# Two graph attention layers followed by an edge-gated message-passing layer

A Trainium2 kernel in raw Bass, and a series of changes to it. Each change is traced through the code, then its result is given.

The kernel handles 2500 nodes in 20 tiles of 128 and 40000 edges in 320 tiles of 125, and walks the edges in 340 steps, 20 per loop iteration. Each `attention_layer` runs `project_nodes`, `edge_weights` and `sum_messages`; each phase runs in blocks that hold programs for the engines, and semaphore counts order the engines. While the first layer sums messages, the sync engine also loads columns of `onehot_a` again through `restore`, and `share` compares them on VectorE during the second layer's projection. `edge_network` then gathers node rows into the 20 slots of `node`; VectorE gates them, TensorE turns and combines them, ScalarE takes the tanh, and TensorE scatters by a one-hot matmul. VectorE adds each result into `acc`, which is normalised and added to `k.x` at the end.

## The inputs

The reference program's inputs, by name, type and shape:

~~~text
x: float32 [2500, 256]
src: int32 [40000]
dst: int32 [40000]
edge_attr_128: float32 [40000, 128]
edge_attr_64: float32 [40000, 64]
L0_gnn_W1: float32 [256, 256]
L0_gnn_att_src1: float32 [4, 64]
L0_gnn_att_dst1: float32 [4, 64]
L0_gnn_b1: float32 [256]
L0_gnn_W2: float32 [256, 256]
L0_gnn_att_src2: float32 [1, 256]
L0_gnn_att_dst2: float32 [1, 256]
L0_gnn_b2: float32 [256]
L1_gnn_W_node: float32 [256, 128]
L1_gnn_b_node: float32 [128]
L1_gnn_W_edge: float32 [128, 128]
L1_gnn_b_edge: float32 [128]
L1_gnn_W_dist: float32 [64, 128]
L1_gnn_b_dist: float32 [128]
L1_gnn_W_comb: float32 [256, 256]
~~~

## The kernel

This version passes the check below. Parts that the changes do not touch are left out, as marked.

~~~python
from contextlib import ExitStack
import concourse.bass as bass
from concourse import mybir
FP32 = mybir.dt.float32
BF16 = mybir.dt.bfloat16
I32 = mybir.dt.int32
ALU = mybir.AluOpType
ACT = mybir.ActivationFunctionType
AX_X = mybir.AxisListType.X
P = 128
N, E = 2500, 40000
D = 256
HID = 128
DE, DC = 128, 64
NT = (N + P - 1) // P
NPAD = NT * P
NLAST = N - (NT - 1) * P
TE = 125
ET = E // TE
KR = 4
ER = ET // KR
EC = KR * TE
STEPS = ET + NT
VC = 4
VP = STEPS // VC
RING = 20
SUM_LAG = 3
LIST = 10
LOAD = 12
GROUP = 5
PER_ITER = 2 * GROUP
FIRST_PART = ET // 2
ATTRS = 2 * 2 * GROUP * 128
EARLY_A, EARLY_B = 3, 1
NOW_A, NOW_B = 38, 6
NA = 125
NB = N // NA
DIV_SHIFT = 16
DIV_MUL = -(-(1 << DIV_SHIFT) // NB)
NEG = -1.0e38
SKIP = 1 << 20
SLOPE = 0.2
EPS = 1e-5
def bcast(ap, dims):
    return bass.AP(tensor=ap.tensor, offset=ap.offset, ap=[ap.ap[0], *dims])
def backwards(ap):
    step, n = ap.ap[-1]
    return bass.AP(tensor=ap.tensor, offset=ap.offset + step * (n - 1), ap=[*ap.ap[:-1], [-step, n]])
def chain(eng, sem):
    count = [0]
    def link(ins):
        count[0] += 1
        ins.then_inc(sem, 1)
        eng.wait_ge(sem, count[0])
    return link
class Kernel:
    def __init__(self, nc, ctx):
        self.nc, self.ctx = nc, ctx
        self.sems = []
    def sb(self, name, shape, dt=FP32, ctx=None):
        return (ctx or self.ctx).enter_context(self.nc.sbuf_tensor(name, shape, dt))
    def ps(self, name, shape, dt=FP32, ctx=None):
        return (ctx or self.ctx).enter_context(self.nc.psum_tensor(name, shape, dt))
    def sem(self, name):
        self.sems.append(self.nc.alloc_semaphore(name=name))
# ... lines 66 to 70 left out
    def dram(self, name, shape, dt=FP32):
        return self.nc.dram_tensor(name, shape, dt).ap()
def keep_for_all(k):
# ... lines 74 to 105 left out
    k.ones3 = k.sb("ones3", [DC + 1, P], BF16)
def load_a(k, eng, column, n):
    part = k.src_a_row.rearrange("p j -> (p j)")[bass.ds(column, n)]
    return eng.dma_start(k.onehot_a[:, bass.ds(column, n)],
                         bass.AP(tensor=part.tensor, offset=part.offset, ap=[[0, NA], [1, n]]))
# ... lines 111 to 133 left out
def prepare_edges(k, block, tmp, bank, src, dst):
# ... lines 135 to 139 left out
    def sb(name, shape, dt=FP32):
        return k.sb(name, shape, dt, tmp)
# ... lines 142 to 246 left out
    def _(sp):
# ... lines 248 to 261 left out
        for i in range(4):
            load_a(k, sp, i * (E // 4), E // 4).then_inc(a_in[i], 16)
        sp.wait_ge(zero_ready, 1)
        for width, at in ((8, k.spread[4]), (2, k.spread[1])):
# ... lines 266 to 315 left out
    def _(dve):
# ... lines 317 to 375 left out
        dve.wait_ge(tr, 2)
        dve.tensor_copy(next_t[:, :, :], ps_t[:, :, 0:ER]).then_inc(tr_used, 1)
        dve.wait_ge(tr, 4)
        dve.wait_ge(tr_used, 2)
# ... lines 380 to 412 left out
    def masks(dve, v):
        share = bass.ds(v * (ET // NT), ET // NT)
        dve.tensor_tensor(k.mask_b[:, share, :], bcast(k.iota_n[0:TE, 0:NB], [[0, ET // NT], [1, NB]]),
                          bcast(src_bt[:, share], [[1, ET // NT], [0, NB]]), ALU.is_equal)
        part = k.onehot_a[:, bass.ds(v * (E // NT), E // NT)]
        dve.tensor_scalar(part, part, k.part_f[0:NA, :], None, ALU.is_equal)
    def rest():
        block.tensor(rest_tensor)
        block.vector(rest_vector)
        @block.gpsimd
        def _(pool):
            pool.wait_ge(start_ready, 1)
            pool.wait_ge(zero_out, 16 * 10)
    k.tile_idx = tile_idx
    return rest, masks
def at_least(eng, sem, value):
    if not isinstance(value, int) or value > 0:
        eng.wait_ge(sem, value)
def rolled(eng, n, body):
    body(0)
    with eng.Fori(1, n - 1) as it:
        body(it)
    body(n - 1)
def rolled_with(eng, n, upto, body):
    body(0, True)
    with eng.Fori(1, min(upto, n - 1)) as it:
        body(it, True)
    for it in range(upto, n - 1):
        body(it, False)
    body(n - 1, upto >= n)
def step_list(eng, regs, table, i, n):
    eng.load(regs, table[0:1, bass.ds(i, 1), 0:len(regs)].rearrange("a i s -> a (i s)"))
    return [eng.snap(r, min_val=0, max_val=n - 1) for r in regs]
def load_weights(k, block, tmp, bank, x, w1, att_s1, att_d1, b1, w2, att_s2, att_d2, b2, w_node, b_node, w_edge, b_edge,
                 w_dist, b_dist, w_comb):
    nc = k.nc
    H, C = att_s1.shape
    att = k.sb("att", [P, 4, D], FP32, tmp)
    prod = k.sb("att_prod", [P, 2, D], FP32, tmp)
    we = k.sb("w_edge", [DE, HID], FP32, tmp)
    wet = k.sb("w_edge_t", [HID, DE], FP32, tmp)
    wc2 = k.sb("w_comb2", [HID, D], FP32, tmp)
    be = k.sb("b_edge", [HID, 1], FP32, tmp)
# ... lines 456 to 469 left out
    def _(act):
# ... lines 471 to 475 left out
        act.dma_start(k.b2[:, :], everywhere(b2, D)).then_inc(loaded, 16)
        act.dma_start(k.bn[:, :], everywhere(b_node, HID)).then_inc(loaded, 16)
        act.dma_start(k.w_dist[DC:DC + 1, :], b_dist.rearrange("(a n) -> a n", a=1)).then_inc(loaded, 16)
        act.dma_start(be[:, :], b_edge.rearrange("(n a) -> n a", a=1)).then_inc(loaded, 16)
        act.dma_start(k.w1[:, :, 0:D], w1.rearrange("(c p) n -> p c n", p=P)).then_inc(loaded, 16)
        act.dma_start(k.w2[:, :, 0:D], w2.rearrange("(c p) n -> p c n", p=P)).then_inc(loaded, 16)
        act.dma_start(k.wn[:, :, :], w_node.rearrange("(c p) n -> p c n", p=P)).then_inc(loaded, 16)
        act.dma_start(k.w_comb1[:, :], w_comb[0:HID, :]).then_inc(loaded, 16)
        act.dma_start(wc2[:, :], w_comb[HID:2 * HID, :]).then_inc(loaded, 16)
        act.dma_start(we[:, :], w_edge).then_inc(loaded, 16)
        act.dma_start(k.w_dist[0:DC, :], w_dist).then_inc(loaded, 16)
# ... lines 487 to 489 left out
    def fold_tensor(pe):
        pe.wait_ge(loaded, 16 * 19)
        pe.wait_ge(k.tile_idx, 1)
        pe.transpose(pt[:, 0:DE], we[:, :], k.ident[:, :]).then_inc(turned, 1)
        pe.wait_ge(turned_out, 1)
        pe.matmul(pw[:, 0:D], wet[:, :], wc2[:, :], start=True, stop=True)
# ... lines 496 to 498 left out
    def _(dve):
        link = chain(dve, dve_chain)
        links.append(link)
        dve.memset(k.x[:, NT - 1, :], 0.0).then_inc(preset, 1)
        link(dve.memset(k.bias3[:, :], 0.0))
        dve.memset(k.ones3[:, :], 1.0)
    def fold_vector(dve):
        link = links[0]
        dve.wait_ge(loaded, 16 * 19)
        for n, (w, heads) in enumerate(((k.w1, H), (k.w1, H), (k.w2, 1), (k.w2, 1))):
            link(dve.tensor_tensor(prod[:, :, :], w[:, :, 0:D], bcast(att[:, n, :], [[0, 2], [1, D]]), ALU.mult))
            at = D + heads * (n % 2)
            link(dve.tensor_reduce(w[:, :, at:at + heads],
                                   prod[:, :, :].rearrange("p c (h n) -> p c h n", h=heads), AX_X, ALU.add))
        dve.wait_ge(turned, 1)
        dve.tensor_copy(wet[:, :], pt[:, 0:DE]).then_inc(turned_out, 1)
        dve.wait_ge(folded, 1)
# ... lines 516 to 527 left out
def project_nodes(k, name, block, tmp, x_in, sums_in, w, heads, table, table_dram, alpha, bias=None,
# ... lines 529 to 555 left out
    CH = 5
# ... lines 557 to 597 left out
    def _(pool):
        for i in range(NT if heads else 0):
            pool.wait_ge(out_ready, i + 1)
            pool.indirect_dma_start(k.spread[heads], bass.IndirectOffsetOnAxis(ap=k.start_at[:, i:i + 1], axis=0),
                                    alpha[:, i, :], None, bounds_check=E - 1,
                                    oob_is_err=False).then_inc(spread_out, 16)
    @block.sync
    def _(sp):
        view = table_dram.rearrange("(i p) c -> p i c", p=P)
        for i in range(0, NT, CH):
            sp.wait_ge(out_ready, i + CH)
            sp.dma_start(view[:, i:i + CH, :], table[:, i:i + CH, :]).then_inc(stored, 16)
        if heads:
            sp.dma_start(k.alpha_dram[heads].rearrange("(i p) c -> p i c", p=P),
                         alpha[:, :, :]).then_inc(stored, 16)
        sp.wait_ge(stored, 16 * (NT // CH + (1 if heads else 0)))
    @block.scalar
    def _(act):
# ... lines 616 to 619 left out
        def body(it):
            for s in range(2):
                v = 2 * it + s
                if not isinstance(v, int) or v + 1 < NT:
                    relu(v + 1, 1 - s)
                act.wait_ge(h_turned, v + 1)
                at_least(act, projected, v - 1)
                act.activation(ht[:, s, :, :], ps_t[s][:, :, :], ACT.Copy).then_inc(ht_ready, 1)
        def relu(v, s):
            at_least(act, h_turned, v - 1)
# ... lines 630 to 632 left out
        def body_sums(it):
            for s in range(2):
# ... lines 635 to 637 left out
                act.activation(ht[:, s, 0, :], ps_t[s][:, 0, :], ACT.Relu, bias=k.b1[:, 0:1])
                act.activation(ht[:, s, 1, :], ps_t[s][:, 1, :], ACT.Relu, bias=k.b1[:, 1:2]).then_inc(ht_ready, 1)
        if norm:
            relu(0, 0)
        rolled(act, NT // 2, body if norm else body_sums)
    @block.tensor
    def _(pe):
        def turn(v, s):
            pe.wait_ge(h_ready, v + 1)
            at_least(pe, ht_ready, v - 1)
            for c in range(2):
                last = pe.transpose(ps_t[s][:, c, :], h[:, s, c * P:(c + 1) * P], k.ident[:, :])
            last.then_inc(h_turned, 1)
        def project(v, s):
            pe.wait_ge(ht_ready, v + 1)
            at_least(pe, out_ready, v - 1)
            for c in range(2):
                last = pe.matmul(ps_o[s][:, :], ht[:, s, c, :], w[:, c, :], start=c == 0, stop=c == 1)
            last.then_inc(projected, 1)
        turn(0, 0)
        def body(it):
            for s in range(2):
                v = 2 * it + s
                if not isinstance(v, int) or v + 1 < NT:
                    turn(v + 1, 1 - s)
                project(v, s)
        rolled(pe, NT // 2, body)
# ... lines 665 to 690 left out
        def body(it):
            for s in range(2):
                v = 2 * it + s
                if not norm and (not isinstance(v, int) or v + 2 < NT):
                    scale(v + 2, s)
                if alongside:
                    alongside(dve, v)
                keep(v, s)
        rolled(dve, NT // 2, body)
def edge_weights(k, name, H, alpha, table, step_ex, table_dram, rows, kept_now, spread_out):
    nc = k.nc
    W = 2 * H
    G = 400 // (H * NB)
    groups = ET // G
    PICKS = 4
# ... lines 706 to 710 left out
    with outer:
# ... lines 712 to 718 left out
        with inner:
# ... lines 720 to 737 left out
            def _(sp):
                sp.dma_start(tab[:, :, :], alpha_dram[0:N, :].rearrange("(a b) h -> a b h", b=NB)).then_inc(tab_in, 16)
                sp.wait_ge(spread_out, 16 * NT)
                sp.dma_start(sparse, spread.rearrange("(p j) c -> p j c", j=EC)).then_inc(sparse_in, 16)
            @block.vector
            def _(dve):
# ... lines 744 to 750 left out
                def body(it):
                    for s in range(PICKS):
                        g = PICKS * it + s
                        dve.wait_ge(rows_read, g + 1)
                        at_least(dve, summed, g + 1 - PICKS)
                        mask = bcast(k.mask_b[:, bass.ds(g * G, G), :], [[NB, G], [0, H], [1, NB]])
                        dve.tensor_tensor(picked[:, s, :, :, :], ps[s][0:TE, :, :, :], mask, ALU.mult).then_inc(masked, 1)
                        if not isinstance(g, int) or g > 0:
                            add_up(g - 1, (s - 1) % PICKS)
                        if H == 1 and s % 2 == 1 and (not isinstance(g, int) or g + PICKS < groups):
                            stage(g + PICKS, s)
# ... lines 762 to 767 left out
                def add_up(g, s):
                    dve.wait_ge(masked, g + 1)
                    dve.tensor_reduce(as_t[:, bass.ds(g * G, G), :], picked[:, s, :, :, :], AX_X,
                                      ALU.add).then_inc(summed, 1)
                rolled(dve, groups // PICKS, body)
                add_up(groups - 1, PICKS - 1)
            @block.scalar
            def _(act):
                def body(it):
                    for s in range(0, PICKS, 2 if H == 1 else 1):
                        g = PICKS * it + s
                        at_least(act, rows_read, g + 1 - PICKS)
                        act.activation(staged[:, s, 0:G * TE], k.onehot_a[:, bass.ds(g * (G * TE), G * TE)],
                                       ACT.Copy).then_inc(staged_ready, 1)
                rolled(act, groups // PICKS, body)
            @block.gpsimd
            def _(pool):
                pool.memset(staged[:, :, G * TE:], 0.0).then_inc(ends_preset, 1)
                pool.indirect_dma_start(first[:, :], None, alpha_dram,
                                        bass.IndirectOffsetOnAxis(ap=k.row_first[:, :], axis=0)
                                        ).then_inc(first_in, 16)
                for s, n in rows.slot.items():
                    pool.indirect_dma_start(rows.ring[:, n, :], None, table_dram,
                                            bass.IndirectOffsetOnAxis(ap=k.step_src[:, s:s + 1], axis=0)
                                            ).then_inc(rows.ring_ready[n], 16)
                for n in range(kept_now):
                    read = -(-rows.end_column(n + 1) // (G * TE))
                    if H > 1:
                        pool.wait_ge(staged_ready, read)
                    else:
                        pool.wait_ge(staged_ready, (read + 1) // 2)
                        at_least(pool, staged_odd, read // 2)
                    rows.keep(k, pool, table_dram, n)
            @block.tensor
            def _(pe):
                pe.wait_ge(split, 6)
                pe.wait_ge(ends_preset, 1)
                def body(it):
                    for s in range(PICKS):
                        g = PICKS * it + s
                        if H > 1:
                            pe.wait_ge(staged_ready, g + 1)
                        else:
                            pe.wait_ge((staged_ready, staged_odd)[s % 2], PICKS // 2 * it + s // 2 + 1)
                        at_least(pe, masked, g + 1 - PICKS)
                        for j in range(G):
                            for n in range(3):
                                last = pe.matmul(ps[s][:, j, :, :], staged[:, s, j * TE:j * TE + P],
                                                 parts[:, n, :, :], start=n == 0, stop=n == 2)
                        last.then_inc(rows_read, 1)
                rolled(pe, groups // PICKS, body)
        tmp = outer
        F = turns[0:ER, 0, :].rearrange("p (h j) -> p h j", h=H)
# ... lines 821 to 848 left out
        def _(sp):
            sp.wait_ge(max_ready, 1)
            sp.dma_start(max_rev.rearrange("(p j) h -> p j h", j=EC), max_rows[:, :, :]).then_inc(max_out, 16)
            sp.wait_ge(ex_ready, 1)
            to = ex_rows.rearrange("(p c) (h q) -> p h c q", c=KR, h=H)
            for h in range(H):
                sp.dma_start(to[:, h], ex[:, h, :].rearrange("p (c q) -> p c q", c=KR)).then_inc(ex_out, 16)
        @block.gpsimd
        def _(pool):
            for n in range(kept_now, rows.n):
                rows.keep(k, pool, table_dram, n)
            pool.wait_ge(max_preset, 1)
            pool.wait_ge(max_out, 16)
            for i in range(NT):
                pool.indirect_dma_start(node_max[:, i, :], None, max_rev,
                                        bass.IndirectOffsetOnAxis(ap=k.start_rev[:, i:i + 1], axis=0),
                                        bounds_check=E - 1, oob_is_err=False).then_inc(max_in, 16)
            pool.wait_ge(ex_preset, 1)
            pool.wait_ge(ex_out, 16 * H)
            for c in range(VC):
                pool.indirect_dma_start(ex_v[:, c, :, :].rearrange("p h q -> p (h q)"), None, ex_rows,
                                        bass.IndirectOffsetOnAxis(ap=k.step_tile_p[:, c:c + 1], axis=0),
                                        bounds_check=ET - 1, oob_is_err=False).then_inc(ex_in, 16)
        @block.scalar
        def _(act):
            act.wait_ge(score_ready, 1)
            act.activation(ex[:, :, :], score[:, :, :], ACT.Exp).then_inc(ex_ready, 1)
            act.wait_ge(self_ready, 1)
            act.activation(self_x[:, :, :], self_e[:, :, :], ACT.Exp).then_inc(self_done, 1)
        @block.tensor
        def _(pe):
# ... lines 880 to 891 left out
            pe.matmul(small_r[0:H, 0:ER], local[:, 0, :], k.mirror[0:ER, P - ER:P], start=True,
                      stop=True).then_inc(turned, 1)
            pe.wait_ge(turned_used, 1)
            pe.matmul(small_r[0:ER, 128:128 + H], across[:, 0, 0:ER], k.ident[0:H, 0:H], start=True,
                      stop=True).then_inc(turned, 1)
            pe.wait_ge(turned_used, 2)
            pe.matmul(small_r[0:ER, 256:256 + H], k.mirror[0:ER, P - ER:P], carry_r[:, :], start=True,
                      stop=True).then_inc(turned, 1)
            pe.wait_ge(turned_used, 3)
            forward(H - 1)
# ... lines 902 to 915 left out
        def _(dve):
# ... lines 917 to 931 left out
            for h in range(H - 1):
                dve.wait_ge(fwd_ready, h + 1)
                dve.tensor_tensor_scan(F[:, h, :], k.stop[:, :], fwd[h][0:ER, 0:EC], NEG, ALU.add, ALU.max)
            dve.wait_ge(turned, 1)
            link(dve.tensor_tensor_scan(across[:, 0, 1:ER + 1], k.row_stop_rev[0:H, :], small_r[0:H, 0:ER], NEG,
                                        ALU.add, ALU.max))
            dve.sem_inc(turned_used, 1)
            dve.wait_ge(turned, 2)
            dve.tensor_copy(carry_r[:, :], small_r[0:ER, 128:128 + H]).then_inc(turned_used, 1)
            dve.wait_ge(turned, 3)
            link(dve.tensor_copy(carry[:, 0, :], small_r[0:ER, 256:256 + H]))
            dve.sem_inc(turned_used, 1)
# ... lines 944 to 990 left out
def sum_messages(k, name, H, table_dram, acc, step_ex, rows, first_tile, tiles):
    nc = k.nc
    cols = D + H
    SUMS = 4
    LAST = STEPS - 1
    AHEAD = 8
    iters = tiles // PER_ITER
    tmp = ExitStack()
    with tmp:
        def sb(n, shape, dt=FP32):
            return k.sb(name + n, shape, dt, tmp)
# ... lines 1002 to 1029 left out
        block = tmp.enter_context(nc.Block())
        def wait_rows(eng, it, s):
            if s in rows.slot:
                eng.wait_ge(rows.ring_ready[rows.slot[s]], 16 * it + 16)
            elif isinstance(it, int) and it == 0:
                eng.wait_ge(rows.kept_ready, 16 * rows.n)
        @block.sync
        def _(sp):
# ... lines 1038 to 1044 left out
            def store(n, g):
                sp.wait_ge(parts_ready, GROUP * (n + 1))
                at = bass.ds((first_tile + GROUP * n) * P, GROUP * P)
                sp.dma_start(k.parts_dram[at, :].rearrange("(t p) c -> p t c", p=P),
                             parts[:, g, :, :]).then_inc(parts_out[g], 16)
            sp.wait_ge(preset, 3)
            load(0, 0)
# ... lines 1052 to 1054 left out
                             ).then_inc(x_in, 16)
            def body(it):
                for g in range(2):
                    n = 2 * it + g
                    store(n, g)
                    if not isinstance(n, int) or n + 2 < 2 * iters:
                        load(n + 2, g)
                if first_tile == 0 and (not isinstance(it, int) or it > 0):
                    restore(it)
            def restore(it, done=k.a_again):
                sp.wait_ge(msg_ready, RING * it)
                n = len(rows.early) * rows.columns
                load_a(k, sp, (it - 1) * n, n).then_inc(done, 16)
            rolled(sp, iters, body)
            if first_tile == 0:
                for it in range(iters, STEPS // RING):
                    restore(it)
                restore(STEPS // RING, k.a_last)
            for g in range(2):
                sp.wait_ge(parts_out[g], 16 * iters)
            if first_tile > 0:
                sp.wait_ge(x_in, 16)
        @block.scalar
        def _(act):
            def index(v, s, landed):
                act.wait_ge(rows.ring_ready[rows.slot[s]], landed)
                act.activation(idx[:, s:s + 1], k.step_src[:, bass.ds(v, 1)], ACT.Copy).then_inc(idx_ready, 1)
            def copy_turned(u, j):
                act.wait_ge(turned, u + 1)
                at_least(act, parts_made, u - 1)
                act.activation(attrs_t[:, j % 2, :, 0:TE], ps_t[j % 2][:, :, 0:TE], ACT.Copy).then_inc(turned_out, 1)
            def copy_parts(u, j, it):
                act.wait_ge(parts_made, u + 1)
                if j % GROUP == 0:
                    at_least(act, parts_out[j // GROUP], 16 * it)
                act.activation(parts[:, j // GROUP, j % GROUP, :], ps_p[j % 2][:, :], ACT.Copy).then_inc(parts_ready, 1)
            for s in range(AHEAD):
                if s in rows.slot:
                    index(RING + s, s, 16)
            def body(it, with_tiles):
                for s in range(RING):
                    v = RING * it + s
                    to = (s + AHEAD) % RING
                    if to in rows.slot and (not isinstance(v, int) or v + AHEAD + RING <= LAST):
                        index(v + AHEAD + RING, to, 16 * it + 16 * (1 + (s + AHEAD) // RING))
                    u, j = PER_ITER * it + s // 2, s // 2
                    if with_tiles and s % 2 == 0:
                        copy_turned(u, j)
                    elif with_tiles:
                        copy_parts(u, j, it)
# ... lines 1105 to 1110 left out
        def _(pool):
            with pool.Fori(1, STEPS // RING) as it:
                for s, n in rows.slot.items():
                    v = RING * it + s
                    pool.wait_ge(idx_ready, len(rows.slot) * (it - 1) + n + 1)
                    pool.wait_ge(msg_ready if H > 1 else summed, v + 1 - RING)
                    pool.sem_inc(gathers_begun, 1)
                    pool.indirect_dma_start(rows.ring[:, n, :], None, table_dram,
                                            bass.IndirectOffsetOnAxis(ap=idx[:, s:s + 1], axis=0)
                                            ).then_inc(rows.ring_ready[n], 16)
        @block.tensor
        def _(pe):
            pe.wait_ge(preset, 3)
            def turn(u, j, it):
                pe.wait_ge(attrs_in[j // GROUP], 32 * it + 32)
                at_least(pe, turned_out, u - 1)
                for n in range(2):
                    last = pe.transpose(ps_t[j % 2][:, n, 0:TE], attrs[:, j // GROUP, n, j % GROUP, :],
                                        k.ident[0:TE, 0:TE])
                last.then_inc(turned, 1)
            def products(u, j):
                pe.wait_ge(turned_out, u + 1)
# ... lines 1133 to 1138 left out
            def body(it, with_tiles):
                for s in range(RING):
                    v, b = RING * it + s, s % SUMS
                    u, j = PER_ITER * it + s // 2, s // 2
                    if with_tiles and s % 2 == 0:
                        turn(u, j, it)
                    pe.wait_ge(msg_ready, v + 1)
                    if H == 1:
                        wait_rows(pe, it, s)
                    at_least(pe, added, v + 1 - SUMS)
                    pe.matmul(ps[b][:, :], onehot[:, b, :], msg[:, b, :] if H > 1 else rows.of(it, s),
                              start=True, stop=True).then_inc(summed, 1)
                    if with_tiles and s % 2 == 1:
                        products(u, j)
            rolled_with(pe, STEPS // RING, iters, body)
        @block.vector
        def _(dve):
# ... lines 1156 to 1162 left out
            def add(v, b, at):
                dve.wait_ge(summed, v + 1)
                at_least(dve, added, v)
                to = acc[:, at, :].rearrange("p a c -> p (a c)")
                dve.tensor_tensor(to, ps[b][:, :], to, ALU.add).then_inc(added, 1)
            def body(it):
                for s in range(RING):
# ... lines 1170 to 1180 left out
                    else:
                        dve.tensor_scalar(onehot[:, b, :], k.iota_n[0:TE, :], k.step_dst[:, step],
                                          step_ex[:, step, :].rearrange("p a c -> p (a c)"), ALU.is_equal,
                                          ALU.mult).then_inc(msg_ready, 1)
                    if not isinstance(v, int) or v >= SUM_LAG:
                        add(v - SUM_LAG, (s - SUM_LAG) % SUMS, bass.ds(before[s % LIST], 1))
                    if first_tile > 0 and isinstance(v, int) and v >= STEPS - NT:
                        i = v - (STEPS - NT)
                        dve.wait_ge(x_in, 16)
                        dve.tensor_tensor(k.x[:, i, :], k.x[:, i, :], k.b2[:, :], ALU.add)
            rolled(dve, STEPS // RING, body)
            before = step_list(dve, regs[0:SUM_LAG], k.node_tile_before, STEPS // LIST, NT)
            for v in range(STEPS - SUM_LAG, STEPS):
                add(v, v % SUMS, bass.ds(before[v + SUM_LAG - STEPS], 1))
def compare_again(k, restored):
    n = restored // NT
    loads = STEPS // RING
    def share(dve, v):
        if isinstance(v, int) and v == 0:
            dve.wait_ge(k.a_again, 16 * (loads - 1))
        if isinstance(v, int) and v > 1:
            dve.wait_ge(k.a_last, 16)
        part = k.onehot_a[:, bass.ds(v * n, n)]
        dve.tensor_scalar(part, part, k.part_f[0:NA, :], None, ALU.is_equal)
    return share
def attention_layer(k, name, H, x_in, sums_in, w, first_tile, tiles, early, kept_now, inputs=None,
                    alongside=None):
    nc = k.nc
    width = D + H
    outer = ExitStack()
    with outer:
# ... lines 1212 to 1215 left out
        tmp = ExitStack()
        with tmp:
            block = tmp.enter_context(nc.Block())
            finish_edges, masks = None, alongside
            if inputs:
                bank = k.ps("prep_bank", [P, 512], FP32, tmp)
                src, dst, x, *weights = inputs
                fold_weights = load_weights(k, block, tmp, bank, x, *weights)
                finish_edges, masks = prepare_edges(k, block, tmp, bank, src, dst)
                fold_weights()
            project_nodes(k, name + "p_", block, tmp, x_in, sums_in, w, H, table, table_dram, alpha,
                          spread_out=spread_out, between=finish_edges, alongside=masks)
        step_ex = k.sb(name + "step_ex", [TE, STEPS, H], FP32, outer)
        rows = Rows(k, name, width, early, 0 if inputs else 2 * ATTRS, outer)
        edge_weights(k, name + "w_", H, alpha, table, step_ex, table_dram, rows, kept_now, spread_out)
        sum_messages(k, name + "s_", H, table_dram, table, step_ex, rows, first_tile, tiles)
        k.free_sems()
def edge_network(k, table_dram, out):
    nc = k.nc
    acc = k.nodes[:, :, 0:D]
    LAST = STEPS - 1
    AHEAD = 8
    MSGS = 4
    FEW = 5
    tmp = ExitStack()
    with tmp:
        def sb(name, shape, dt=FP32):
            return k.sb("e_" + name, shape, dt, tmp)
        def sem(name):
            return k.sem("e_" + name)
        idx = sb("idx", [TE, RING], I32)
        node = sb("node", [TE, RING, HID])
        parts = sb("parts", [P, RING, D + HID])
        gated = sb("gated", [TE, 2, HID])
        gated_t = sb("gated_t", [HID, 2, TE])
        z = sb("z", [TE, 2, D])
        onehot = sb("onehot", [TE, MSGS, P])
        msg = sb("msg", [TE, MSGS, D])
        square = parts[:, :, :].rearrange("p s c -> p (s c)")[:, 0:NT * D].rearrange("p (i c) -> p i c", c=D)
        norm = sb("norm", [P, NT])
        ps_t = [k.ps(f"e_turn{i}", [HID, P], FP32, tmp) for i in range(2)]
        ps_z = [k.ps(f"e_z{i}", [TE, D], FP32, tmp) for i in range(2)]
        ps_s = [k.ps(f"e_sum{i}", [P, D], FP32, tmp) for i in range(4)]
        idx_ready = sem("idx_ready")
        node_in = [sem(f"node_in{s}") for s in range(RING)]
        parts_in = [sem(f"parts_in{s}") for s in range(RING)]
        gathers_begun = sem("gathers_begun")
        gated_ready = sem("gated_ready")
        turned = sem("turned")
        turned_out = sem("turned_out")
        combined = sem("combined")
        z_ready = sem("z_ready")
        msg_ready = sem("msg_ready")
        onehot_ready = sem("onehot_ready")
        summed = sem("summed")
        added = sem("added")
# ... lines 1272 to 1279 left out
        def _(sp):
            regs = [sp.alloc_register(f"e_edge_tile{s}") for s in range(LIST)]
            def body(it):
                for s in range(RING):
                    if s % LIST == 0:
                        tiles = step_list(sp, regs, k.edge_tile, RING // LIST * it + s // LIST, ET)
                    at_least(sp, z_ready, RING * it + s + 1 - RING)
                    sp.dma_start(parts[:, s, :], k.parts_dram[bass.ds(tiles[s % LIST] * P, P), :]
                                 ).then_inc(parts_in[s], 16)
            rolled(sp, STEPS // RING, body)
            for i in range(0, NT, FEW):
                whole = min(FEW, NT - 1 - i)
                sp.wait_ge(done, i + whole)
                sp.dma_start(out[i * P:(i + whole) * P, :].rearrange("(i p) c -> p i c", p=P),
                             k.x[:, i:i + whole, :]).then_inc(out_done, 16)
            sp.wait_ge(done, NT)
            sp.dma_start(out[(NT - 1) * P:N, :], k.x[0:NLAST, NT - 1, :]).then_inc(out_done, 16)
            sp.wait_ge(out_done, 16 * (NT // FEW + 1))
        @block.gpsimd
        def _(pool):
            for s in range(RING):
                pool.indirect_dma_start(node[:, s, :], None, table_dram,
                                        bass.IndirectOffsetOnAxis(ap=k.step_src[:, s:s + 1], axis=0)
                                        ).then_inc(node_in[s], 16)
            with pool.Fori(1, STEPS // RING) as it:
                for s in range(RING):
                    v = RING * it + s
                    pool.wait_ge(idx_ready, v + 1 - RING)
                    pool.wait_ge(gated_ready, v + 1 - RING)
                    pool.sem_inc(gathers_begun, 1)
                    pool.indirect_dma_start(node[:, s, :], None, table_dram,
                                            bass.IndirectOffsetOnAxis(ap=idx[:, s:s + 1], axis=0)
                                            ).then_inc(node_in[s], 16)
        @block.scalar
        def _(act):
            def index(v, s, landed):
                act.wait_ge(node_in[s], landed)
                act.activation(idx[:, s:s + 1], k.step_src[:, bass.ds(v, 1)], ACT.Copy).then_inc(idx_ready, 1)
            def copy_turned(v, s):
                act.wait_ge(turned, v + 1)
                at_least(act, combined, v - 1)
                act.activation(gated_t[:, s % 2, :], ps_t[s % 2][:, 0:TE], ACT.Copy).then_inc(turned_out, 1)
            def tanh(v, s):
                act.wait_ge(z_ready, v + 1)
                at_least(act, summed, v + 1 - MSGS)
                act.activation(msg[:, s % MSGS, :], z[:, s % 2, :], ACT.Tanh).then_inc(msg_ready, 1)
            copy_turned(0, 0)
            def body(it):
                for s in range(RING):
                    v = RING * it + s
                    if not isinstance(v, int) or v + AHEAD + RING <= LAST:
                        if isinstance(v, int) and v == 0:
                            for i in range(AHEAD):
                                index(RING + i, i, 16)
                        index(v + AHEAD + RING, (s + AHEAD) % RING, 16 * it + 16 * (1 + (s + AHEAD) // RING))
                    if not isinstance(v, int) or v + 1 <= LAST:
                        copy_turned(v + 1, s + 1)
                    if not isinstance(v, int) or v > 0:
                        tanh(v - 1, (s - 1) % RING)
            body(0)
            with act.Fori(1, STEPS // RING - 2) as it:
                body(it)
            for it in range(STEPS // RING - 2, STEPS // RING):
                body(it)
            tanh(LAST, LAST % RING)
            for i in range(0, NT, FEW):
                act.wait_ge(added, STEPS)
                act.activation(square[:, i:i + FEW, :], acc[:, i:i + FEW, :], ACT.Square).then_inc(square_ready, 1)
            act.wait_ge(squared, 1)
            act.activation(norm[:, :], norm[:, :], ACT.Sqrt).then_inc(rooted, 1)
        @block.tensor
        def _(pe):
            def turn(v, s):
                pe.wait_ge(gated_ready, v + 1)
                at_least(pe, turned_out, v - 1)
                pe.transpose(ps_t[s % 2][:, 0:TE], gated[:, s % 2, :], k.ident[0:TE, 0:TE]).then_inc(turned, 1)
            def combine(v, s):
                pe.wait_ge(turned_out, v + 1)
                at_least(pe, z_ready, v - 1)
                pe.matmul(ps_z[s % 2][:, :], gated_t[:, s % 2, :], k.w_comb1[:, :], start=True,
                          stop=True).then_inc(combined, 1)
            def scatter(v, s):
                b = s % MSGS
                pe.wait_ge(msg_ready, v + 1)
                pe.wait_ge(onehot_ready, v + 1)
                at_least(pe, added, v + 1 - MSGS)
                pe.matmul(ps_s[b][:, :], onehot[:, b, :], msg[:, b, :], start=True, stop=True).then_inc(summed, 1)
            turn(0, 0)
            def body(it):
                for s in range(RING):
                    v = RING * it + s
                    if not isinstance(v, int) or v + 1 <= LAST:
                        turn(v + 1, s + 1)
                    combine(v, s)
                    if not isinstance(v, int) or v >= 2:
                        scatter(v - 2, (s - 2) % RING)
            rolled(pe, STEPS // RING, body)
            scatter(LAST - 1, (LAST - 1) % RING)
            scatter(LAST, LAST % RING)
        @block.vector
        def _(dve):
            link = chain(dve, dve_chain)
            regs = [dve.alloc_register(f"e_tile{s}") for s in range(LIST)]
            link(dve.memset(acc, 0.0))
            def gate(v, s, it):
                dve.wait_ge(node_in[s % RING], 16 * it + 16)
                dve.wait_ge(parts_in[s % RING], 16 * it + 16)
                at_least(dve, turned, v - 1)
                dve.tensor_tensor(gated[:, s % 2, :], node[:, s % RING, :], parts[0:TE, s % RING, D:D + HID],
                                  ALU.mult).then_inc(gated_ready, 1)
            def add_part(v, s):
                dve.wait_ge(combined, v + 1)
                at_least(dve, msg_ready, v - 1)
                dve.tensor_tensor(z[:, s % 2, :], ps_z[s % 2][:, :], parts[0:TE, s % RING, 0:D],
                                  ALU.add).then_inc(z_ready, 1)
            def place(v, s):
                at_least(dve, summed, v + 1 - MSGS)
                dve.tensor_scalar(onehot[:, s % MSGS, :], k.iota_n[0:TE, :], k.step_dst[:, bass.ds(v, 1)], None,
                                  ALU.is_equal).then_inc(onehot_ready, 1)
            def add(v, s, at):
                dve.wait_ge(summed, v + 1)
                at_least(dve, added, v)
                to = acc[:, at, :].rearrange("p a c -> p (a c)")
                dve.tensor_tensor(to, ps_s[s % MSGS][:, :], to, ALU.add).then_inc(added, 1)
            gate(0, 0, 0)
            gate(1, 1, 0)
            def body(it):
                for s in range(RING):
                    if s % LIST == 0:
                        before = step_list(dve, regs, k.node_tile_before, RING // LIST * it + s // LIST, NT)
                    v = RING * it + s
                    if not isinstance(v, int) or v + 2 <= LAST:
                        gate(v + 2, s + 2, it + (s + 2) // RING)
                    add_part(v, s)
                    place(v, s)
                    if not isinstance(v, int) or v >= SUM_LAG:
                        add(v - SUM_LAG, (s - SUM_LAG) % RING, bass.ds(before[s % LIST], 1))
            rolled(dve, STEPS // RING, body)
            before = step_list(dve, regs[0:SUM_LAG], k.node_tile_before, STEPS // LIST, NT)
            for v in range(STEPS - SUM_LAG, STEPS):
                add(v, v % RING, bass.ds(before[v + SUM_LAG - STEPS], 1))
            dve.wait_ge(added, STEPS)
            for i in range(0, NT, FEW):
                dve.wait_ge(square_ready, i // FEW + 1)
                last = dve.tensor_reduce(norm[:, i:i + FEW], square[:, i:i + FEW, :], AX_X, ALU.add)
            link(last)
            dve.tensor_tensor(norm[:, NT - 1:NT], norm[:, NT - 1:NT], k.no_node[:, :], ALU.add).then_inc(squared, 1)
            dve.wait_ge(rooted, 1)
            link(dve.reciprocal(norm[:, :], norm[:, :]))
            for i in range(NT):
                dve.scalar_tensor_tensor(k.x[:, i, :], acc[:, i, :], norm[:, i:i + 1], k.x[:, i, :], ALU.mult,
                                         ALU.add).then_inc(done, 1)
def graph_kernel(nc, x, src, dst, edge_attr_128, edge_attr_64, w1, att_s1, att_d1, b1, w2, att_s2, att_d2, b2,
                 w_node, b_node, w_edge, b_edge, w_dist, b_dist, w_comb, out):
    with ExitStack() as ctx:
        k = Kernel(nc, ctx)
        k.alpha_dram = {4: k.dram("alpha4", [NPAD, 8]), 1: k.dram("alpha1", [NPAD, 2])}
        node_dram = k.dram("node_dram", [NPAD, HID])
        keep_for_all(k)
        inputs = (src, dst, x, w1, att_s1, att_d1, b1, w2, att_s2, att_d2, b2, w_node, b_node, w_edge, b_edge,
                  w_dist, b_dist, w_comb)
        k.ea, k.ed, k.x_dram = edge_attr_128, edge_attr_64, x
        k.parts_dram = k.dram("parts_dram", [ET * P, D + HID])
        k.a_again, k.a_last = nc.alloc_semaphore(name="a_again"), nc.alloc_semaphore(name="a_last")
        restored = EARLY_A * STEPS // RING * 2 * (D + 4)
        attention_layer(k, "a", 4, k.x, 0, k.w1, 0, FIRST_PART, EARLY_A, NOW_A, inputs)
        attention_layer(k, "b", 1, k.nodes, 4, k.w2, FIRST_PART, ET - FIRST_PART, EARLY_B, NOW_B,
                        alongside=compare_again(k, restored))
        tmp = ExitStack()
        with tmp:
            block = tmp.enter_context(nc.Block())
            project_nodes(k, "c_", block, tmp, k.x, 1, k.wn, 0, k.nodes[:, :, 0:HID], node_dram, None, k.bn)
        edge_network(k, node_dram, out)
_INS = ['x', 'src', 'dst', 'edge_attr_128', 'edge_attr_64'] + ['L0_gnn_' + n for n in (
    'W1', 'att_src1', 'att_dst1', 'b1', 'W2', 'att_src2', 'att_dst2', 'b2')] + ['L1_gnn_' + n for n in (
        'W_node', 'b_node', 'W_edge', 'b_edge', 'W_dist', 'b_dist', 'W_comb')]
def kernel(**inputs):
    import numpy as _np
    import concourse.bacc as _bacc
    from concourse import mybir as _mybir
    from concourse.bass_utils import run_bass_kernel_spmd as _run
    nc = _bacc.Bacc("TRN2", target_bir_lowering=False, num_devices=1)
    arrays, args = {}, []
    for name in _INS:
        a = _np.ascontiguousarray(inputs[name])
        arrays[f"in_{name}_dram"] = a
        args.append(nc.dram_tensor(f"in_{name}_dram", a.shape, _mybir.dt.from_np(a.dtype), kind="ExternalInput").ap())
    out = nc.dram_tensor("out_0_dram", (N, D), _mybir.dt.float32, kind="ExternalOutput").ap()
# ... lines 1468 to 1471 left out
~~~

## The check

Each version is built for the chip and then run in the instruction-level simulator with its race detector on. The run must end, and the outputs must be finite and agree with the reference within bounds. A version can fail by a data race (a PSUM bank conflict among them), a semaphore race, a deadlock, NaN or inf, wrong values, a read of memory that it has not written, or a refusal by the build. The simulator fills memory that was never written with NaN and refuses most reads of bytes that still belong to an earlier tile.

## Change 1, to the kernel above

~~~diff
--- before.py
+++ after.py
@@ -1199,7 +1199,7 @@
         if isinstance(v, int) and v == 0:
             dve.wait_ge(k.a_again, 16 * (loads - 1))
         if isinstance(v, int) and v > 1:
-            dve.wait_ge(k.a_last, 16)
+            dve.wait_ge(k.a_again, 16 * loads)
         part = k.onehot_a[:, bass.ds(v * n, n)]
         dve.tensor_scalar(part, part, k.part_f[0:NA, :], None, ALU.is_equal)
     return share
~~~

For every `v > 1` known at build time, `share` now waits for `16 * loads` on `k.a_again` instead of 16 on `k.a_last`. Two things are to be checked: whether the last load's columns of `onehot_a` have landed before `share` compares them, and whether the increments that `restore` puts on `k.a_again` add up to `16 * loads`.

`restore(STEPS // RING, k.a_last)` issues the last load. It passes `k.a_last` as `done`, so `load_a(k, sp, (it - 1) * n, n).then_inc(done, 16)` puts that load's 16 on `k.a_last`. The new wait looks at `k.a_again`, which counts only the other loads, so it is not tied to the last columns of `onehot_a`.

In the first layer `iters` is 160 // 10 = 16. `rolled(sp, iters, body)` calls `restore` for 1 to 14 in its loop and for 15 in its last call; `body(0)` skips it. `range(iters, STEPS // RING)` holds only 16. That makes 16 loads with the default `done=k.a_again`, or 256. `loads` is 340 // 20 = 17, so `16 * loads` is 272.

`share` runs on VectorE under `rolled(dve, NT // 2, body)`. Its wait for 256 at `v == 0` is met. The next integer `v` above 1 is 18, in `body(9)`. There VectorE needs 272, all sixteen increments are already in the 256, and the seventeenth load feeds the other semaphore. VectorE stays there, and the kernel deadlocks.

Verdict: it deadlocks.

Result: the version deadlocked.

~~~text
DeadlockException: Deadlock detected!
simulate(): machine quiescent with 13 timeline(s) still parked — deadlock:
  The program has branches, so an instruction said to be still to come may never run.
  Core 0: DVE is stuck at I-4564 (TensorScalarPtr, kernel.py:1204): a_again (Sem100) is 256 and must be >= 272. Everything found on this core that adds to it has run; SP I-2074 (DMACopy, kernel.py:109) is the last in program order.
  Core 0: ACT is stuck at I-4581 (EventSemaphore, just before kernel.py:780): barrier_Pool_Activation_PE_DVE_SP_release (Sem97) is 0 and must be >= 1. PL I-4590 (EventSemaphore, just before kernel.py:785) would add 4, but comes 7 instruc
~~~

## Change 2, to the kernel above

~~~diff
--- before.py
+++ after.py
@@ -1061,15 +1061,14 @@
                         load(n + 2, g)
                 if first_tile == 0 and (not isinstance(it, int) or it > 0):
                     restore(it)
-            def restore(it, done=k.a_again):
+            def restore(it):
                 sp.wait_ge(msg_ready, RING * it)
                 n = len(rows.early) * rows.columns
-                load_a(k, sp, (it - 1) * n, n).then_inc(done, 16)
+                load_a(k, sp, (it - 1) * n, n).then_inc(k.a_again, 16)
             rolled(sp, iters, body)
             if first_tile == 0:
-                for it in range(iters, STEPS // RING):
+                for it in range(iters, STEPS // RING + 1):
                     restore(it)
-                restore(STEPS // RING, k.a_last)
             for g in range(2):
                 sp.wait_ge(parts_out[g], 16 * iters)
             if first_tile > 0:
~~~

The change makes every `restore`, the last one included, increment `k.a_again`, and leaves the waits in `share` as they are. Two things are to be checked: whether `k.a_last` reaches the 16 that `share` waits for at `v > 1`, and whether `16 * (loads - 1)` on `k.a_again` means that the first `loads - 1` loads into `onehot_a` have landed.

The diff removes `restore(STEPS // RING, k.a_last)`, the call that brought `k.a_last` to `then_inc`; `restore` now names `k.a_again` itself. `dve.wait_ge(k.a_last, 16)` has lost that increment. Its first execution is at `v` = 18, in the last `body` of `rolled(dve, NT // 2, body)`, so the wait at `v == 0` is met earlier.

`rolled(sp, iters, body)` gives `restore(1)` to `restore(15)`, and the new range gives 16 and 17. Seventeen loads put 272 on `k.a_again`, while `share` waits for 16 * 16 = 256. `restore` waits only for `msg_ready`, so a load can start without the one before it having landed.

The Trainium skill, "DMA: Bandwidth & Descriptors", states that a later DMA sharing the semaphore can fill the count before an earlier one has landed. It also says that on HWDGE, which `sp` uses, unused engines' counts are written at issue: 125 rows use 5 engines, so the last load adds 11 before its data. The 256 can therefore include the seventeenth load in place of earlier counts. The wait does not fix which loads it proves: a semaphore race.

Verdict: it fails with a semaphore race.

Result: the version failed with a semaphore race.

~~~text
SemaphoreRace: DVE (I-4450) waits for semaphore $100 a_again >= 256, which can be met by SP (I-2064) (incremented it to 16), SP (I-2064) (incremented it to 32), SP (I-2064) (incremented it to 48), SP (I-2064) (incremented it to 64), SP (I-2064) (incremented it to 80), SP (I-2064) (incremented it to 96), SP (I-2064) (incremented it to 112), SP (I-2064) (incremented it to 128), SP (I-2064) (incremented it to 144), SP (I-2064) (incremented it to 160), SP (I-2064) (incremented it to 176), SP (I-2064) (incremented it to 192), SP (I-2064) (incremented it to 208), SP (I-2064) (incremented it to 224), SP (I-2072) (incremented it to 240), SP (I-2074) (incremented it to 256) and also by SP (I-2064) (incremented it to 32), SP (I-2064) (incremented it to 48), SP (I-2064) (incremented it to 64), SP (I-2064) (incremented it to 80), SP (I-2064) (incremented it to 96), SP (I-2064) (incremented it to 112), SP (I-2064) (incremented it to 128), SP (I-2064) (incremented it to 144), SP (I-2064) (incremented it to 160), SP (I-2064) (incremented it to 176), SP (I-2064) (incremented it to 192), SP (I-2064) (incremented it to 208), SP (I-2064) (incremented it to 224), SP (I-2072) (incremented it to 240), SP (I-2074) (incremented it to 256), SP (I-2076) (incremented it to 272): on hardware the wait may pa [cut]
~~~

## Change 3, to the kernel above

~~~diff
--- before.py
+++ after.py
@@ -1061,15 +1061,14 @@
                         load(n + 2, g)
                 if first_tile == 0 and (not isinstance(it, int) or it > 0):
                     restore(it)
-            def restore(it, done=k.a_again):
+            def restore(it):
                 sp.wait_ge(msg_ready, RING * it)
                 n = len(rows.early) * rows.columns
-                load_a(k, sp, (it - 1) * n, n).then_inc(done, 16)
+                load_a(k, sp, (it - 1) * n, n).then_inc(k.a_again, 16)
             rolled(sp, iters, body)
             if first_tile == 0:
-                for it in range(iters, STEPS // RING):
+                for it in range(iters, STEPS // RING + 1):
                     restore(it)
-                restore(STEPS // RING, k.a_last)
             for g in range(2):
                 sp.wait_ge(parts_out[g], 16 * iters)
             if first_tile > 0:
@@ -1199,7 +1198,7 @@
         if isinstance(v, int) and v == 0:
             dve.wait_ge(k.a_again, 16 * (loads - 1))
         if isinstance(v, int) and v > 1:
-            dve.wait_ge(k.a_last, 16)
+            dve.wait_ge(k.a_again, 16 * loads)
         part = k.onehot_a[:, bass.ds(v * n, n)]
         dve.tensor_scalar(part, part, k.part_f[0:NA, :], None, ALU.is_equal)
     return share
@@ -1228,6 +1227,8 @@
         step_ex = k.sb(name + "step_ex", [TE, STEPS, H], FP32, outer)
         rows = Rows(k, name, width, early, 0 if inputs else 2 * ATTRS, outer)
         edge_weights(k, name + "w_", H, alpha, table, step_ex, table_dram, rows, kept_now, spread_out)
+        if inputs:
+            k.a_again = k.nc.alloc_semaphore(name="a_again")
         sum_messages(k, name + "s_", H, table_dram, table, step_ex, rows, first_tile, tiles)
         k.free_sems()
 def edge_network(k, table_dram, out):
@@ -1440,7 +1441,6 @@
                   w_dist, b_dist, w_comb)
         k.ea, k.ed, k.x_dram = edge_attr_128, edge_attr_64, x
         k.parts_dram = k.dram("parts_dram", [ET * P, D + HID])
-        k.a_again, k.a_last = nc.alloc_semaphore(name="a_again"), nc.alloc_semaphore(name="a_last")
         restored = EARLY_A * STEPS // RING * 2 * (D + 4)
         attention_layer(k, "a", 4, k.x, 0, k.w1, 0, FIRST_PART, EARLY_A, NOW_A, inputs)
         attention_layer(k, "b", 1, k.nodes, 4, k.w2, FIRST_PART, ET - FIRST_PART, EARLY_B, NOW_B,
~~~

The change drops `k.a_last`, counts all loads of `restore` on `k.a_again`, and allocates that semaphore after `edge_weights` of the first layer. Two things are to be checked: whether `k.a_again` is allocated before each use and stays reserved until the last wait in `share`, and whether its value `16 * (loads - 1)` proves that the first `loads - 1` loads have landed.

`if inputs:` allocates `k.a_again` in the first layer, before `sum_messages`, and `restore` reads the attribute only when called. `share` reads it in the second layer, where `inputs` is `None` and no new allocation happens. The allocation uses `k.nc.alloc_semaphore`, not `k.sem`, the method that appends to `self.sems`. Every use comes after the allocation, and this place does not decide.

`restore` runs for 1 to 17, so `k.a_again` ends at 272. The wait for `16 * loads`, first executed at `v` = 18, needs all of it and is sound. At `v == 0` the wait is for 256, and `v` from 1 to 17 adds no wait.

By the Trainium skill, "DMA: Bandwidth & Descriptors", a load of 125 rows issued on HWDGE, as here from `sp`, runs on 5 engines, and the remaining 11 counts are written at issue. Seventeen issued loads give 187. Five engines that have each finished fourteen loads add 70, which makes 257. Their rows of loads 15 and 16 can then still be missing when `share` goes on to compare them. The threshold is a semaphore race.

Verdict: it fails with a semaphore race.

Result: the version failed with a semaphore race.

~~~text
SemaphoreRace: DVE (I-4452) waits for semaphore $201 a_again >= 256, which can be met by SP (I-2064) (incremented it to 16), SP (I-2064) (incremented it to 32), SP (I-2064) (incremented it to 48), SP (I-2064) (incremented it to 64), SP (I-2064) (incremented it to 80), SP (I-2064) (incremented it to 96), SP (I-2064) (incremented it to 112), SP (I-2064) (incremented it to 128), SP (I-2064) (incremented it to 144), SP (I-2064) (incremented it to 160), SP (I-2064) (incremented it to 176), SP (I-2064) (incremented it to 192), SP (I-2064) (incremented it to 208), SP (I-2064) (incremented it to 224), SP (I-2072) (incremented it to 240), SP (I-2074) (incremented it to 256) and also by SP (I-2064) (incremented it to 32), SP (I-2064) (incremented it to 48), SP (I-2064) (incremented it to 64), SP (I-2064) (incremented it to 80), SP (I-2064) (incremented it to 96), SP (I-2064) (incremented it to 112), SP (I-2064) (incremented it to 128), SP (I-2064) (incremented it to 144), SP (I-2064) (incremented it to 160), SP (I-2064) (incremented it to 176), SP (I-2064) (incremented it to 192), SP (I-2064) (incremented it to 208), SP (I-2064) (incremented it to 224), SP (I-2072) (incremented it to 240), SP (I-2074) (incremented it to 256), SP (I-2076) (incremented it to 272): on hardware the wait may pa [cut]
~~~
